# A change to a kernel

A Trainium2 kernel in raw Bass. Each change is traced through the code before it is run; then its result is given, and at the end why.

## The inputs

From the reference program:

~~~python
kernel_name = 'mk_sandwich_d2_jaxref_r8_311a29'
~~~

The reference program's inputs, by name, type and shape:

~~~text
L0_attn_x: float32 [1, 1024, 512]
L0_attn_Wq: float32 [512, 512]
L0_attn_Wkv: float32 [512, 256]
L0_attn_Wo: float32 [512, 512]
L0_attn_bo: float32 [512]
L0_ffn_gate_t: int32 [1792, 512]
L0_ffn_up_t: int32 [1792, 512]
L0_ffn_down_t: int32 [512, 1792]
L0_ffn_gate_s: float32 [1792]
L0_ffn_up_s: float32 [1792]
L0_ffn_down_s: float32 [512]
L1_ffn_gate_w: float32 [1376, 512]
L1_ffn_up_w: float32 [1376, 512]
L1_ffn_down_w: float32 [512, 1376]
L1_ffn_gate_a: float32 [16, 512]
L1_ffn_gate_b: float32 [1376, 16]
L1_ffn_up_a: float32 [16, 512]
L1_ffn_up_b: float32 [1376, 16]
L1_ffn_down_a: float32 [16, 1376]
L1_ffn_down_b: float32 [512, 16]
~~~

## The kernel

This version passes the check below. Parts that the changes do not touch are left out, as marked.

~~~python
from contextlib import ExitStack
import concourse.bass as bass
from concourse import mybir
P = 128
T, D = 1024, 512
NT, ND = T // P, D // P
H, G, HD = 32, 8, 16
REP = H // G
TERMS = ((0, 0), (0, 1), (1, 0), (1, 1), (0, 2), (2, 0))
QROWS = HD * len(TERMS)
MROWS = 3
RING = 3
LEAD = 6
UNITS = REP * (NT // 2) * 3
NEG = -1.0e30
LN_EPS = 1.0e-5
FF0, FF1, RANK = 1792, 1376, 16
N0, N1 = FF0 // P, -(-FF1 // P)
TAIL = FF1 - (N1 - 1) * P
FF1P = N1 * P
LAGS = D // 2 + 1
TOPK = 6
SENT = -3.0e38
# ... lines 24 to 31 stand in the diff
def row_tile(pos):
    return NT - 1 - (pos - LEAD) % NT
def unit(pos, h, c):
    before = sum(REP * len(chunks(row_tile(i))) for i in range(pos))
    return before + len(chunks(row_tile(pos))) * h + c
def chunks(qt):
    if qt < NT // 2:
        return [(0, (qt + 1) * P, True)]
    return [(0, D, False), (D, (qt + 1) * P, True)]
EARLY_UNITS = REP * len(chunks(row_tile(0)))
AHEAD_UNITS = UNITS + unit(LEAD, 0, 0)
class Chain:
    def __init__(self, engine, sem, base=0):
        self.engine, self.sem, self.n = engine, sem, base
    def later(self, instruction):
        self.n = self.n + 1
        instruction.then_inc(self.sem, 1)
    def settle(self):
        self.engine.wait_ge(self.sem, self.n)
    def __call__(self, instruction):
        self.later(instruction)
        self.settle()
def build(nc, x_in, Wq, Wkv, Wo, bo, gate_t, up_t, down_t, gate_s, up_s, down_s,
          gate_w, up_w, down_w, gate_a, gate_b, up_a, up_b, down_a, down_b, dft, power, inverse, out):
    with ExitStack() as ctx:
        def sb(name, shape, dt=F32):
            return ctx.enter_context(nc.sbuf_tensor(name, shape, dt))
        def sem(name):
            return ctx.enter_context(nc.semaphore(name))
# ... lines 61 to 64 left out
        def room(kib, shape, dt=F32):
            n = 1
            for k in shape:
                n *= k
            words = -(-n * (4 if dt in (F32, I32) else 2) // 4)
            start = int(kib * 256)
            assert start + words <= ARENA * 256
            v = arena[:, start:start + words]
            v = v if dt == F32 else v.bitcast(dt)
            names = "abcd"[:len(shape)]
            if len(shape) > 1:
                v = v.rearrange("p (" + " ".join(names) + ") -> p " + " ".join(names),
                                **{names[i]: shape[i] for i in range(len(shape))})
            return v
# ... lines 79 to 81 left out
        w0g = room(37, [ND, FF0], F16)
        w0u = room(51, [ND, FF0], F16)
# ... lines 84 to 89 left out
        osb = room(176, [T])
        recb = room(180, [T])
        ctxn = room(184, [T])
        vall = room(188, [NT, G, HD])
        junk = room(192, [REP, D], BF16)
        vcur = room(196, [NT, 32])
        strip = room(197, [D], BF16)
        wq = room(80, [ND, D])
        wkv = room(88, [ND, 2 * G * HD])
        wk = room(92, [ND, P])
        xnt = room(96, [ND, T])
        xn = room(152, [NT, D])
        prep_p = [room(at, [2, D]) for at in (28, 32, 128, 132)]
        prep_n = [room(at, [4, D], F16) for at in (192, 198, 112, 116)]
        row_late = room(172, [D])
        prep_pw = room(188.25, [FF1])
# ... lines 106 to 114 stand in the diff
        w1g = room(80, [2, ND, FF1], F16)
        w1u = room(101.5, [2, ND, FF1], F16)
        xt = room(123, [NCH, 2, ND, CH], F16)
        y = room(139, [SUB, D])
        u_sb = room(143, [2, CH])
        sg = room(145, [2, CH])
        hs = room(147, [2, CH])
        hid = room(149, [2, 2, CH], F16)
        top = room(151, [SUB, 8])
        wspec = room(152, [ND, CH])
        wback = room(152, [SUB, D])
        sqp = room(156, [2, 2, ND, CH], F16)
        wt = room(164, [2, ND, CH], F16)
        sq = room(168, [2, 2, CH])
        corr = room(172, [SUB, D + 2])
        expc = room(176.25, [SUB, D])
        nat = room(180.25, [2, SUB, 2, D], F16)
# ... lines 132 to 140 left out
        mv = sb("mv", [P, NT, 2])
        var = sb("var", [P, NT])
        rstd = sb("rstd", [P, NT])
        nw = sb("nw", [P, 3, NT])
# ... lines 145 to 151 left out
        ps = ctx.enter_context(nc.psum_tensor("ps", [P, 8, 512], F32))
        def s_bank(g, u):
            if isinstance(g, int) and EARLY_UNITS <= UNITS * g + u < AHEAD_UNITS:
                return ps[:, (UNITS * g + u) % 4, :]
            return ps[:, u % 2, :]
        st_bank = lambda n: ps[:, 2 + 2 * (n % 2):4 + 2 * (n % 2), :]
        o_bank = ps[:, 6:8, :]
# ... lines 159 to 168 left out
        piece0, res_ready, pieces_ready = sem("piece0"), sem("res_ready"), sem("pieces_ready")
        pieces_stored = [sem("pieces_stored0"), sem("pieces_stored1")]
        kt_loaded, qt_loaded, ones_ready = sem("kt_loaded"), sem("qt_loaded"), sem("ones_ready")
        s_ready, s_taken = sem("s_ready"), sem("s_taken")
        m3_ready, mt_ready, mt_stored, m_loaded = sem("m3_ready"), sem("mt_ready"), sem("mt_stored"), sem("m_loaded")
        st_ready, p_ready, masked, pv_done, vcur_ready = sem("st_ready"), sem("p_ready"), sem("masked"), sem("pv_done"), sem("vcur_ready")
        o_taken, den_stored, den_loaded = sem("o_taken"), sem("den_stored"), sem("den_loaded")
        rec_ready, rec_stored, rec_loaded = sem("rec_ready"), sem("rec_stored"), sem("rec_loaded")
        ctx_ready, ctx_stored, ctx_stored_last = sem("ctx_ready"), sem("ctx_stored"), sem("ctx_stored_last")
        out_done = sem("out_done")
        def rsqrt(link, n):
            v, r = var[:, 0:n], rstd[:, 0:n]
            link(nc.vector.tensor_scalar(r.bitcast(I32), v.bitcast(I32), -0.5, float(0x5F3759DF), ALU.mult, ALU.add))
            for _ in range(3):
                link(nc.vector.tensor_tensor(nw[:, 0, 0:n], r, r, ALU.mult))
                link(nc.vector.scalar_tensor_tensor(out=nw[:, 1, 0:n], in0=nw[:, 0, 0:n], scalar=-0.5, in1=v,
# ... lines 185 to 202 stand in the diff
        y_ready, y_free = sem("y_ready"), sem("y_free")
        tr_done = [sem(f"tr_done{j}") for j in range(4 * NCH)]
        nat_ready = sem("nat_ready")
        rows_loaded, late_row_loaded = sem("rows_loaded"), sem("late_row_loaded")
        scales0_loaded, scales0_ready = sem("scales0_loaded"), sem("scales0_ready")
        w0_cast = [sem(f"w0_cast{i}") for i in range(3)]
        w0_loaded = [sem(f"w0_loaded{i}") for i in range(3)]
        lora_added = sem("lora_added")
        lora_clear, lora_split, lora_stacked = sem("lora_clear"), sem("lora_split"), sem("lora_stacked")
        lora_w_loaded = [sem(f"lora_w_loaded{i}") for i in range(4)]
        lora_in, lora_ready, lora_taken = sem("lora_in"), sem("lora_ready"), sem("lora_taken")
        lora_stored = [sem(f"lora_stored{i}") for i in range(4)]
        prep_loaded = [sem(f"prep_loaded{b}") for b in range(4)]
        prep_done = sem("prep_done")
        prep_stored = [sem(f"prep_stored{b}") for b in range(4)]
        exps_ready, pw_stored, pw_loaded = sem("exps_ready"), sem("pw_stored"), sem("pw_loaded")
        prep_chain = sem("prep_chain")
# ... lines 220 to 226 stand in the diff
        f_ready, f_taken, sq_ready, sqh_ready, sqp_ready, c_ready = (
            sem("f_ready"), sem("f_taken"), sem("sq_ready"), sem("sqh_ready"), sem("sqp_ready"), sem("c_ready"))
        top_ready, e_ready = sem("top_ready"), sem("e_ready")
        corr_taken, b_ready, unfolded = sem("corr_taken"), sem("b_ready"), sem("unfolded")
        wf_ready, wf_taken, prod_ready, prodh_ready, prodp_ready = (
            sem("wf_ready"), sem("wf_taken"), sem("prod_ready"), sem("prodh_ready"), sem("prodp_ready"))
        f1_ready = sem("f1_ready")
        x_done, pick_done = sem("x_done"), sem("pick_done")
        w16_d = [dram("w0g_d", [FF0, D], F16), dram("w0u_d", [FF0, D], F16), dram("w0d_d", [D, FF0], BF16)]
        lora_d = dram("lora_d", [2, FF1, D])
        lorad_d = dram("lorad_d", [D, FF1])
        w1n_d = dram("w1n_d", [4, FF1, D], F16)
        w1dn_d = dram("w1dn_d", [2, D, FF1P], F16)
        pw_d = dram("pw_d", [FF1P])
        drow_d = dram("drow_d", [D])
        row_b = sb("row_b", [P, D], F32)
# ... lines 243 to 252 left out
        wsum = sb("wsum", [P, 8])
        rsum = sb("rsum", [P, 8])
        notdc = sb("notdc", [P, 1])
        NB = 2 * N1 + ND
        A_AT = (0, D, 2 * D)
        NA = 2 * D + FF1
        lora_a = room(112, [NA])
        lora_ares = room(122, [NA])
        lora_ap = room(37, [3, NA], BF16)
        lora_at = room(51.5, [NA], BF16)
        lora_bs = room(56.5, [NB, P], BF16)
        lora_bt = room(63, [NB, P], BF16)
        lora_b = room(69.5, [NB, RANK])
        lora_bres = room(71.25, [NB, RANK])
        lora_out = room(176, [4, D])
        lora_w = room(152, [4, D])
# ... lines 269 to 280 stand in the diff
            return 1, (n - FIRST1) // N1, (n - FIRST1) % N1
        def rows_of(n):
            layer, _, ht = place(n)
            return TAIL if layer and ht == N1 - 1 else P
        def is_last(n):
            layer, _, ht = place(n)
            return ht == (N0, N1)[layer] - 1
        def order_of(n):
            layer, c, _ = place(n)
            return NCH * layer + c
        def y_bank(k, i):
            return (6, 4)[k % 2] + i
        def height(m, n):
            return TAIL if m < 2 and n == N1 - 1 else P
        def sp_early(sp):
            sp.dma_start(sc0[:, 0, :], gate_s.rearrange("(n p) -> p n", p=P), allow_slow_non_contiguous=True).then_inc(scales0_loaded, 16)
            sp.dma_start(sc0[:, 1, :], up_s.rearrange("(n p) -> p n", p=P), allow_slow_non_contiguous=True).then_inc(scales0_loaded, 16)
            sp.dma_start(row_b[:, :], bo.rearrange("(a d) -> a d", a=1).broadcast_to([P, D])).then_inc(rows_loaded, 16)
# ... lines 299 to 305 stand in the diff
                sp.dma_start(lora_b[:, m * N1:(m + 1) * N1 - 1, :], b[0:full, :].rearrange("(n p) r -> p n r", p=P)).then_inc(lora_in, 16)
                sp.dma_start(lora_b[0:TAIL, (m + 1) * N1 - 1, :], b[full:FF1, :]).then_inc(lora_in, 16)
            sp.dma_start(lora_b[:, 2 * N1:NB, :], down_b.rearrange("(n p) r -> p n r", p=P)).then_inc(lora_in, 16)
            for at, a in zip(A_AT, (gate_a, up_a, down_a)):
                sp.dma_start(lora_a[0:RANK, at:at + a.shape[1]], a).then_inc(lora_in, 16)
        def sp_lora_stack(sp):
            sp.wait_ge(lora_split, 1)
            sp.dma_start_transpose(lora_bt[:, :, :], lora_bs.rearrange("p n c -> p (n c)")).then_inc(lora_stacked, 16)
            for t, (_, piece) in enumerate(TERMS):
                sp.dma_start(lora_at[RANK * t:RANK * (t + 1), :], lora_ap[0:RANK, piece, :]).then_inc(lora_stacked, 16)
        def lora_tile(w, m, n, j):
            if m < 2:
                return w[m][n * P:n * P + height(m, n), :]
            return w[2][n * P:(n + 1) * P, j * (FF1 // 4):(j + 1) * (FF1 // 4)]
        def sp_weights0(sp, i):
            sp.wait_ge(w0_cast[i], 16)
# ... lines 322 to 329 left out
        def hidden_store(sp, ht, then_load=None):
# ... lines 331 to 354 left out
            sp.dma_start_transpose(dst, w1n_d[i]).then_inc(w1_loaded[loaded], 16)
        def w1d_transposes(sp, n0, n1, loaded):
            for piece in range(2):
                sp.dma_start_transpose(w1d[:, piece, n0:n1, :], w1dn_d[piece, :, n0 * P:n1 * P]).then_inc(w1_loaded[loaded], 16)
        def sp_rest(sp):
            transposes(sp, "attn", 0)
            sp.wait_ge(o_ready, SUB * NCH)
            sp.dma_start(row_late, bo.rearrange("(a d) -> a d", a=1).broadcast_to([P, D])).then_inc(late_row_loaded, 16)
            transposes(sp, "attn", 1)
            transposes(sp, "attn", 2)
            sp.wait_ge(o_free, SUB * 3)
            sp.dma_start(row_b[:, :], down_s.rearrange("(a d) -> a d", a=1).broadcast_to([P, D])).then_inc(rows_loaded, 16)
            hidden_store(sp, 8, 10)
            hidden_store(sp, 9)
            hidden_store(sp, 10)
            sp.wait_ge(exps_ready, 1)
# ... lines 371 to 377 stand in the diff
            transposes(sp, "ffn", 0)
            w1_transpose(sp, w1g[:, 1], 1, 0)
            transposes(sp, "attn", 3)
            down_store(sp, 0)
            w1_transpose(sp, w1u[:, 0], 2, 1)
            down_store(sp, 1)
            transposes(sp, "lags", 0)
            transposes(sp, "ffn", 1)
            down_store(sp, 2)
            down_store(sp, 3)
            sp.wait_ge(f1_ready, 1)
            sp.dma_start(drow_d.rearrange("(n p) -> p n", p=P), f1[:, :], allow_slow_non_contiguous=True).then_inc(drow_stored, 16)
            sp.wait_ge(pd_stored, 16 * ND)
            w1_transpose(sp, w1u[:, 1], 3, 1)
            transposes(sp, "rolled", 0)
            sp.wait_ge(gu_ready, FIRST1)
# ... lines 394 to 401 left out
            sp.dma_start(row_b[:, :], drow_d.rearrange("(a d) -> a d", a=1).broadcast_to([P, D])).then_inc(drow_loaded, 16)
            transposes(sp, "ffn", 3)
            transposes(sp, "rolled", 2)
            transposes(sp, "lags", 3)
            out_store(sp, 0)
            transposes(sp, "rolled", 3)
            for c in range(1, NCH):
                out_store(sp, c)
            sp.wait_ge(out_done, 16 * NCH)
        W1D_CUT = 5
        def out_store(sp, c):
            sp.wait_ge(x_done, c + 1)
            sp.dma_start(out[0].rearrange("(t p) d -> p t d", p=P)[:, SUB * c:SUB * (c + 1), :],
                         x[:, SUB * c:SUB * (c + 1), :]).then_inc(out_done, 16)
        def moments(link):
            link.settle()
# ... lines 418 to 425 stand in the diff
                                                   ALU.subtract, ALU.mult))
            link.settle()
        def shifted(link, c, to, first=False):
            was = shift[:, SUB * c:SUB * (c + 1)]
            link(nc.vector.scalar_tensor_tensor(out=was if first else moved[:, :], in0=mv[:, 0:SUB, 0], scalar=-1.0, in1=rstd[:, 0:SUB],
                                                op0=ALU.mult, op1=ALU.mult))
            if not first:
                link(nc.vector.tensor_tensor(to, was, moved[:, :], ALU.add))
        def row_stats(link, of):
            for i in range(SUB):
                link.later(nc.vector.bn_stats(stats[:, i, :], of[:, i, :]))
        def added(link, c, first=False):
            for i in range(SUB):
                xi = x[:, SUB * c + i, :]
                link.later(nc.vector.scalar_tensor_tensor(out=xi, in0=y[:, i, :], scalar=rstd[:, i:i + 1], in1=xi,
                                                          op0=ALU.mult, op1=ALU.add))
# ... lines 442 to 444 left out
            link(nc.vector.tensor_scalar(rstd[:, 0:SUB], rstd[:, 0:SUB], XS, None, ALU.mult))
        def normalised_rows(link, c):
            normalised(link, x[:, SUB * c:SUB * (c + 1), :])
        def after_attention(dve, link, c):
            for i in range(SUB):
# ... lines 450 to 452 left out
                nc.vector.tensor_tensor(y[:, i, :], ps[:, OUT_BANK[c] + i, :], bias, ALU.add).then_inc(o_free, 1)
                dve.wait_ge(o_free, n + 1)
                link.later(nc.vector.bn_stats(stats[:, i, :], y[:, i, :]))
# ... lines 456 to 459 left out
        def scaled_rows(dve, link, k):
            for i in range(SUB):
                n = SUB * k + i
                dve.wait_ge(y_ready, n + 1)
                nc.vector.tensor_tensor(y[:, i, :], ps[:, y_bank(k, i), :], row_b[:, :], ALU.mult).then_inc(y_free, 1)
                dve.wait_ge(y_free, n + 1)
                link.later(nc.vector.bn_stats(stats[:, i, :], y[:, i, :]))
# ... lines 467 to 480 left out
            row_stats(link, y)
            moments(link)
            added(link, c)
            normalised_rows(link, c)
            pieces(dve, link, use_of("rolled", c))
        def last_norm(dve, link, c):
            dve.wait_ge(drow_loaded, 16)
            scaled_rows(dve, link, NCH + c)
            moments(link)
            shifted(link, c, moved[:, :])
            for i in range(SUB):
                link.later(nc.vector.tensor_scalar(y[:, i, :], y[:, i, :], rstd[:, i:i + 1], moved[:, i:i + 1], ALU.mult, ALU.add))
            link.settle()
            xc = x[:, SUB * c:SUB * (c + 1), :]
            nc.vector.tensor_tensor(xc, xc, y, ALU.add).then_inc(x_done, 1)
# ... lines 496 to 515 stand in the diff
            dve.wait_ge(unfolded, c + 1)
        def pieces(dve, link, use):
            if use > 1:
                dve.wait_ge(tr_done[use - 2], 16 * SUB)
            for i in range(SUB):
                link.later(nc.vector.tensor_copy(nat[:, use % 2, i, 0, :], y[:, i, :]))
            link.settle()
            for i in range(SUB):
                nc.vector.tensor_tensor(nat[:, use % 2, i, 1, :], y[:, i, :], nat[:, use % 2, i, 0, :], ALU.subtract).then_inc(nat_ready, 1)
            dve.wait_ge(nat_ready, SUB * (use + 1))
        def exponent(link, to, of, least):
            link(nc.vector.tensor_scalar(to.bitcast(I32), of.bitcast(I32), EXPONENT, None, ALU.bitwise_and))
            link(nc.vector.tensor_scalar(to, to, least, None, ALU.max))
        def inverse_of(link, to, of, shift):
            link(nc.vector.tensor_scalar(to.bitcast(I32), of.bitcast(I32), -1.0, float((254 + shift) << 23), ALU.mult, ALU.add))
        def lora_pieces(dve, link):
# ... lines 532 to 536 left out
            link.later(nc.vector.tensor_copy(p[:, :, slots[0][0], :], b))
            link(nc.vector.tensor_copy(ap[0], a))
            link.later(nc.vector.tensor_tensor(r, b, p[:, :, slots[0][0], :], ALU.subtract))
            link(nc.vector.tensor_tensor(ar, a, ap[0], ALU.subtract))
            link.later(nc.vector.tensor_copy(p[:, :, slots[1][0], :], r))
            link(nc.vector.tensor_copy(ap[1], ar))
            link.later(nc.vector.tensor_tensor(p[:, :, slots[2][0], :], r, p[:, :, slots[1][0], :], ALU.subtract))
            for piece in range(2):
                for t in slots[piece][1:]:
                    link.later(nc.vector.tensor_copy(p[:, :, t, :], p[:, :, slots[piece][0], :]))
            link.settle()
            nc.vector.tensor_tensor(ap[2], ar, ap[1], ALU.subtract).then_inc(lora_split, 1)
# ... lines 549 to 563 left out
        def hidden_tiles(dve, tiles):
            for ht in tiles:
# ... lines 566 to 576 left out
                for m in range(2):
                    chain.later(nc.vector.tensor_scalar(q[0:h, 2 * m, :], p[:, m, :], ie1[0:h, m, :], None, ALU.mult))
                chain.settle()
                for m in range(2):
                    nc.vector.scalar_tensor_tensor(out=q[0:h, 2 * m + 1, :], in0=p[:, m, :], scalar=ie1[0:h, m, :],
                                                   in1=q[0:h, 2 * m, :], op0=ALU.mult, op1=ALU.subtract).then_inc(prep_done, 1)
# ... lines 583 to 590 left out
        def prepare_down(dve, link, o):
            v, e, ie, high, low = prep_dp, f1[:, o:o + 1], ie1[:, 0, :], prep_dn[:, 0, 0:FF1], prep_dn[:, 1, 0:FF1]
# ... lines 593 to 602 left out
            link(nc.vector.tensor_scalar(high, v, ie, None, ALU.mult))
            nc.vector.scalar_tensor_tensor(out=low, in0=v, scalar=ie, in1=high, op0=ALU.mult, op1=ALU.subtract).then_inc(pd_done, 1)
# ... lines 605 to 607 left out
        def peaks(dve, link, c):
            if c == 0:
                link(nc.vector.memset(corr[:, :, D:D + 2], SENT))
            for i in range(SUB):
                k = SUB * c + i
                dve.wait_ge(c_ready, k + 1)
                cr, p = corr[:, i, :], ps[:, 2 + i, :]
                link.later(nc.vector.tensor_scalar(cr[:, 0:LAGS], p[:, 0:LAGS], 2.0 ** -14, None, ALU.mult))
                nc.vector.tensor_scalar(cr[:, LAGS:D], p[:, D - LAGS:0:-1], 2.0 ** -14, None, ALU.mult).then_inc(corr_taken, 1)
                link.settle()
# ... lines 618 to 635 left out
        def spectra(dve, link, c):
            dve.wait_ge(wf_taken, 2 * (c + 1))
            dve.wait_ge(sqp_ready, 2 * (c + 1))
            half = ND // 2
            t = y.rearrange("p i (a n) -> p (i a) n", a=2)
            for j in range(half):
                a, b = spec[c % 2][:, j, :], spec[c % 2][:, half + j, :]
                al, be = wspec[:, j, :], wspec[:, half + j, :]
                link.later(nc.vector.tensor_tensor(t[:, 0, :], a, al, ALU.mult))
                link.later(nc.vector.tensor_tensor(t[:, 1, :], b, be, ALU.mult))
                link.later(nc.vector.tensor_tensor(t[:, 2, :], a, be, ALU.mult))
                link.later(nc.vector.tensor_tensor(t[:, 3, :], b, al, ALU.mult))
                link.settle()
                if j == 0:
                    link.later(nc.vector.scalar_tensor_tensor(out=a, in0=t[:, 1, :], scalar=notdc[:, 0:1], in1=t[:, 0, :],
                                                              op0=ALU.mult, op1=ALU.add))
                    link(nc.vector.tensor_tensor(b, t[:, 2, :], t[:, 3, :], ALU.subtract))
                    nc.vector.tensor_copy(b[0:1, :], t[0:1, 1, :]).then_inc(prod_ready, 1)
                else:
                    link.later(nc.vector.tensor_tensor(a, t[:, 0, :], t[:, 1, :], ALU.add))
                    nc.vector.tensor_tensor(b, t[:, 2, :], t[:, 3, :], ALU.subtract).then_inc(prod_ready, 1)
                    link.settle()
                dve.wait_ge(prod_ready, half * c + j + 1)
# ... lines 659 to 708 left out
        def lora_take(act, k):
            m, n, _ = lora_jobs[k]
# ... lines 711 to 714 left out
            nc.scalar.copy(lora_out[0:h, k % 4, 0:w], ps[0:h, lora_bank(k), 0:w]).then_inc(lora_taken, 1)
# ... lines 716 to 727 left out
        def act_rest(act):
            act.wait_ge(scales0_ready, 1)
            for n in range(TILES):
                for c in range(NCH):
                    if n == ROWS_AT[c]:
                        spectrum_take(act, c)
                    if n == LAGS_AT[c]:
                        lag_terms(act, c)
                    if n == SPEC_AT[c]:
                        weight_spectrum_take(act, c)
                    if n == PROD_AT[c]:
                        product_high(act, c)
                    if n == BACK_AT[c]:
# ... lines 741 to 745 left out
        def act_tile(act, n):
            layer, _, ht = place(n)
# ... lines 748 to 752 left out
            nc.scalar.activation(sg[0:h, b, :], ps[0:h, b, 0:CH], ACT.Silu, scale=gate[0:h, ht:ht + 1]).then_inc(sg_ready, 1)
            nc.scalar.activation(u_sb[0:h, b, :], ps[0:h, b, CH:2 * CH], ACT.Copy, scale=up[0:h, ht:ht + 1]).then_inc(gu_free, 1)
# ... lines 755 to 760 left out
        def halves(bank):
            return ps[:, bank, :].rearrange("p (f n) -> p f n", f=2)
        def spectrum_take(act, c):
            if c >= 2:
                act.wait_ge(prodp_ready, 2 * (c - 1))
            for j in range(2):
# ... lines 767 to 773 left out
                nc.scalar.copy(sqp[:, c % 2, 0, 2 * j:2 * j + 2, :], sq[:, j]).then_inc(sqh_ready, 1)
# ... lines 775 to 791 left out
        def product_high(act, c):
            act.wait_ge(c_ready, SUB * (c + 1))
            for j in range(2):
                act.wait_ge(prod_ready, 2 * c + j + 1)
                nc.scalar.copy(sqp[:, c % 2, 0, j:ND:2, :], spec[c % 2][:, j:ND:2, :]).then_inc(prodh_ready, 1)
        def back_take(act, c):
            act.wait_ge(sums_ready, c + 1)
            for i in range(SUB):
                k = SUB * c + i
                act.wait_ge(b_ready, k + 1)
                nc.scalar.activation(wback[:, i, :], ps[:, 2 + i, :], ACT.Copy, scale=rsum[:, k:k + 1]).then_inc(back_taken, 1)
        def pool_lora(pool):
            for k, (m, n, j) in enumerate(lora_jobs):
# ... lines 805 to 807 left out
                nc.gpsimd.tensor_tensor(lora_out[0:h, k % 4, 0:w], lora_out[0:h, k % 4, 0:w], lora_w[0:h, k % 4, 0:w],
                                        ALU.add).then_inc(lora_added, 1)
        def pool_rest(pool):
            for n in range(TILES):
                for c in range(NCH):
                    if n == ROWS_AT[c]:
                        power_low(pool, c)
                    if n == PROD_AT[c]:
# ... lines 816 to 820 left out
        def power_low(pool, c):
            for j in range(2):
                pool.wait_ge(sqh_ready, 2 * c + j + 1)
                nc.gpsimd.tensor_tensor(sqp[:, c % 2, 1, 2 * j:2 * j + 2, :], sq[:, j], sqp[:, c % 2, 0, 2 * j:2 * j + 2, :],
                                        ALU.subtract).then_inc(sqp_ready, 1)
        def product_low(pool, c):
            for j in range(2):
                pool.wait_ge(prodh_ready, 2 * c + j + 1)
                nc.gpsimd.tensor_tensor(sqp[:, c % 2, 1, j:ND:2, :], spec[c % 2][:, j:ND:2, :], sqp[:, c % 2, 0, j:ND:2, :],
                                        ALU.subtract).then_inc(prodp_ready, 1)
# ... lines 831 to 838 left out
        def pool_low(pool, n):
            h, b = rows_of(n), n % 2
            pool.wait_ge(hi_ready, n + 1)
            nc.gpsimd.tensor_tensor(hid[0:h, 1, b, :], hs[0:h, b, :], hid[0:h, 0, b, :], ALU.subtract).then_inc(hid_ready, 1)
        TWO = ((0, 0), (0, 1))
        THREE = ((0, 0), (0, 1), (1, 0))
        def lora_job(pe, k, m, n, j):
# ... lines 846 to 851 left out
            nc.tensor.matmul(ps[0:h, lora_bank(k), 0:w], lora_bt[0:QROWS, m * N1 + n, 0:h],
                             lora_at[0:QROWS, A_AT[m] + j * w:A_AT[m] + (j + 1) * w], start=True, stop=True).then_inc(lora_ready, 1)
        OUT_BANK = (4, 6, 4, 2)
        def pe_rest(pe):
# ... lines 856 to 858 left out
            def out_rows(c, i, chunks_of_ctx):
                for kt in chunks_of_ctx:
                    last = nc.tensor.matmul(ps[:, OUT_BANK[c] + i, :], ctxt[:, kt, (SUB * c + i) * P:(SUB * c + i + 1) * P], wo[:, kt, :],
# ... lines 862 to 880 left out
            for n in range(TILES):
                for c in range(NCH):
                    if n == ROWS_AT[c]:
                        rows_spectrum(pe, c)
                    if n == CORR_AT[c]:
                        correlate(pe, c)
                    if n == SPEC_AT[c]:
                        weight_spectra(pe, c)
                    if n == BACK_AT[c]:
# ... lines 890 to 895 left out
        STAGES = sorted([(at[c], s, c) for s, at in enumerate((ROWS_AT, CORR_AT, SPEC_AT, BACK_AT)) for c in range(NCH)])
        def banks_free(pe, stage, c):
            at = [(s, k) for _, s, k in STAGES].index((stage, c))
            if at == 0:
                pe.wait_ge(o_free, SUB * 4)
            else:
                _, before, k = STAGES[at - 1]
                pe.wait_ge((sq_ready, corr_taken, wf_taken, back_taken)[before], 2 * (k + 1))
        def folded(ft):
            return [(n, kt) for n, (f, kt) in enumerate(FORWARD) if f == ft]
        def forward(pe, x_of, ready):
            for ft in range(ND):
                product(pe, ps[:, 2 + ft // 2, CH * (ft % 2):CH * (ft % 2 + 1)], lambda w, k: dft_sb[:, w, k[0], :],
                        lambda r, k: x_of[:, r, k[1], :], ready if ft % 2 else None, folded(ft))
        def rows_spectrum(pe, c):
            pe.wait_ge(tables_loaded, 48)
            pe.wait_ge(tr_done[use_of("ffn", c)], 16 * SUB)
            banks_free(pe, 0, c)
            forward(pe, xt[:, c], f_ready)
        def correlate(pe, c):
            pe.wait_ge(sqp_ready, 2 * (c + 1))
            banks_free(pe, 1, c)
            for i in range(SUB):
                product(pe, ps[:, 2 + i, 0:LAGS], lambda w, kt: sqp[:, c % 2, w, kt, i * P:(i + 1) * P],
                        lambda r, kt: pow_sb[:, r, kt, :], c_ready)
        def weight_spectra(pe, c):
            pe.wait_ge(tr_done[use_of("lags", c)], 16 * SUB)
# ... lines 923 to 934 stand in the diff
                    last = nc.tensor.matmul(to, lhs(w, kt), rhs(r, kt), start=(kt, w, r) == (parts[0], 0, 0),
                                            stop=(kt, w, r) == (parts[-1], 1, 0))
            if ready:
                last.then_inc(ready, 1)
        def pe_hidden(pe, n):
            layer, c, ht = place(n)
            h, b = rows_of(n), n % 2
            if ht == 0:
                pe.wait_ge(tr_done[use_of(("attn", "rolled")[layer], c)], 16 * SUB)
            if n == FIRST1:
                pe.wait_ge(w1_loaded[0], 32)
                pe.wait_ge(w1_loaded[1], 32)
            if n >= 2:
                pe.wait_ge(gu_free, n - 1)
                pe.wait_ge(sg_ready, n - 1)
            terms = (TWO, THREE)[layer]
            for o in range(2):
                w = ((lambda p: w0g, lambda p: w0u), (lambda p: w1g[:, p], lambda p: w1u[:, p]))[layer][o]
                for kt in range(ND):
                    for t in terms:
                        last = nc.tensor.matmul(ps[0:h, b, CH * o:CH * (o + 1)], w(t[0])[:, kt, ht * P:ht * P + h], xt[:, c, t[1], kt, :],
                                                start=(kt, t) == (0, terms[0]), stop=(kt, t) == (ND - 1, terms[-1]))
            last.then_inc(gu_ready, 1)
        def pe_down(pe, n):
# ... lines 959 to 971 left out
            for i in range(SUB):
                for t in terms:
                    down = (w0d, w1d[:, t[1]])[layer]
                    last = nc.tensor.matmul(ps[:, y_bank(k, i), :], hid[0:h, t[0], b, i * P:(i + 1) * P], down[0:h, ht, :],
# ... lines 976 to 989 left out
        def load_q(sp, g):
            for s, (qp, _) in enumerate(TERMS):
# ... lines 992 to 1020 left out
        def ctx_store(sp, g, upper, stored=None):
# ... lines 1022 to 1025 left out
        def sp_group(sp, g, shape, upper=0, w0=None):
# ... lines 1027 to 1071 left out
        def row_max(dve, g, pos, first):
            qt = row_tile(pos)
            for h in range(REP):
                for c, (k0, k1, diagonal) in enumerate(chunks(qt)):
# ... lines 1076 to 1078 left out
                    if diagonal:
                        to = mx[:, h, qt:qt + 1] if c == 0 else mx2[:, h, qt - NT // 2:qt - NT // 2 + 1]
# ... lines 1081 to 1085 left out
                        nc.vector.tensor_tensor_reduce(
                            out=junk[:, h, 0:w], in0=s_bank(g, u)[:, 0:w], in1=strip[:, D - w:D], scale=1.0, scalar=3.0 * NEG,
                            op0=ALU.add, op1=ALU.max, accum_out=to).then_inc(s_taken, 1)
# ... lines 1089 to 1091 left out
        def max_pieces(dve, g):
            dve.wait_ge(s_taken, UNITS * (g + 1))
            n = Chain(dve, max_chain, 4 * g)
            half = NT // 2
            n(nc.vector.tensor_tensor(mx[:, :, half:NT], mx[:, :, half:NT], mx2[:, :, :], ALU.max))
# ... lines 1097 to 1100 left out
            n(nc.vector.scalar_tensor_tensor(out=mr[:, :, :], in0=mx[:, :, :], scalar=-1.0, in1=p3[:, 0],
                                             op0=ALU.mult, op1=ALU.subtract))
            n(nc.vector.tensor_copy(p3[:, 1], mr[:, :, :]))
            nc.vector.tensor_tensor(p3[:, 2], mr[:, :, :], p3[:, 1], ALU.subtract).then_inc(m3_ready, 1)
# ... lines 1105 to 1116 left out
        def dve_group(dve, g, shape):
            for kt in range(NT):
                to = ahead(g, kt, shape)
                if to:
                    row_max(dve, *to, False)
                    if to[1] == NT - 1:
                        max_pieces(dve, to[0])
# ... lines 1124 to 1142 left out
        def scores(pe, g, pos, h, c, first):
            qt = row_tile(pos)
            u = unit(pos, h, c)
            k0, k1, _ = chunks(qt)[c]
# ... lines 1147 to 1185 left out
        def pe_group(pe, g, shape):
            pe.wait_ge(m_loaded, 16 * (g + 1))
            for kt in range(NT):
                to = ahead(g, kt, shape)
                halves = 2 if kt < NT // 2 else 1
                for slot in range(REP * halves):
                    h, half = divmod(slot, halves)
                    if to:
                        scores(pe, *to, h, half, False)
                    scores_t(pe, g, kt, h, half if halves == 2 else 1, shape)
# ... lines 1196 to 1203 left out
        def _(sp):
            for half in range(2):
                sp.dma_start(x[:, 4 * half:4 * half + 4, :], x_in[0].rearrange("(t p) d -> p t d", p=P)[:, 4 * half:4 * half + 4, :]).then_inc(x_loaded[half], 16)
            sp.dma_start(wkv, Wkv.rearrange("(c p) n -> p c n", p=P)).then_inc(wkv_loaded, 16)
            sp.dma_start(wq, Wq.rearrange("(c p) n -> p c n", p=P)).then_inc(wq_loaded, 16)
            for upper in range(2):
                half = slice(upper * D // 2, (upper + 1) * D // 2)
                sp.dma_start(wo[upper * P // 2:(upper + 1) * P // 2, :, :],
                             Wo[half, :].rearrange("(c p) n -> p c n", p=P // 2)).then_inc(wo_loaded, 16)
# ... lines 1213 to 1215 left out
            for j in range(1 + ND):
# ... lines 1217 to 1220 left out
                if j == 0:
                    sp.wait_ge(pieces_stored[0], 48)
                    for s, (_, kp) in enumerate(TERMS):
# ... lines 1224 to 1255 left out
        def _(pool):
# ... lines 1257 to 1279 left out
        def _(dve):
            link = Chain(dve, dve_chain)
            link.later(nc.vector.memset(m3[:, :], 0.0))
# ... lines 1283 to 1286 left out
            for t in range(NT):
                if t == 4:
                    dve.wait_ge(x_loaded[1], 16)
                link.later(nc.vector.bn_stats(stats[:, t, :], x[:, t, :]))
            link.settle()
            for t in range(NT):
                link.later(nc.vector.bn_aggr(mv[:, t, :], stats[:, t, :]))
            link.settle()
            link(nc.vector.tensor_scalar(var[:, :], mv[:, :, 1], LN_EPS, None, ALU.add))
            rsqrt(link, NT)
            for t in range(NT):
                nc.vector.tensor_scalar(xn[:, t, :], x[:, t, :], mv[:, t, 0:1], rstd[:, t:t + 1],
                                        ALU.subtract, ALU.mult).then_inc(xn_ready, 1)
            lora_pieces(dve, link)
            for j in range(1 + ND):
# ... lines 1302 to 1306 left out
                nc.vector.tensor_tensor(res[:, b, :], ps[:, 2 + 2 * b:4 + 2 * b, :].rearrange("p b n -> p (b n)"), pc[0][:, b, :],
                                        ALU.subtract).then_inc(res_ready, 1)
                dve.wait_ge(res_ready, j + 1)
                link(nc.vector.tensor_copy(pc[1][:, b, :], res[:, b, :]))
                nc.vector.tensor_tensor(pc[2][:, b, :], res[:, b, :], pc[1][:, b, :], ALU.subtract).then_inc(pieces_ready, 1)
# ... lines 1312 to 1330 left out
        def _(act):
# ... lines 1332 to 1334 left out
            for t in range(NT):
                act.wait_ge(xnt_psum, t + 1)
                nc.scalar.copy(xnt[:, :, t * P:(t + 1) * P],
                               ps[:, t, :].rearrange("p (c q) -> p c q", c=ND)).then_inc(xnt_ready, 1)
            for j in range(1 + ND):
# ... lines 1340 to 1346 left out
                nc.scalar.copy(pc[0][:, b, :], ps[:, 2 + 2 * b:4 + 2 * b, :].rearrange("p b n -> p (b n)")).then_inc(piece0, 1)
                if j == 0:
                    act.wait_ge(v_psum, 1)
                    nc.scalar.copy(vall[:, :, :, :].rearrange("p t g d -> p (t g d)"),
                                   ps[:, 6:8, :].rearrange("p b n -> p (b n)")).then_inc(v_ready, 1)
# ... lines 1352 to 1362 left out
        def _(pe):
            pe.wait_ge(ident_ready, 1)
            for t in range(NT):
                pe.wait_ge(xn_ready, t + 1)
                for c in range(ND):
                    last = nc.tensor.transpose(ps[:, t, c * P:(c + 1) * P], xn[:, t, c * P:(c + 1) * P], ident[:, :])
# ... lines 1369 to 1372 left out
            def project(j, weights, between):
                for half in range(2):
                    for c in range(ND):
                        last = nc.tensor.matmul(ps[:, 2 + 2 * (j % 2) + half, :], weights(c), xnt[:, c, half * 512:(half + 1) * 512],
                                                start=c == 0, stop=c == ND - 1)
                        if (half, c) == (1, ND - 1):
                            last.then_inc(proj_psum, 1)
                        between(half * ND + c)
# ... lines 1381 to 1387 left out
            for t in range(NT):
                for c in range(ND):
                    last = nc.tensor.matmul(ps[:, 6 + t // 4, (t % 4) * P:(t % 4 + 1) * P], xnt[:, c, t * P:(t + 1) * P],
# ... lines 1391 to 1411 left out
                while done * left < len(LORA_LATE) * (i + 1):
                    k = LORA_LATE[done]
                    lora_job(pe, k, *lora_jobs[k])
                    done += 1
            pe.wait_ge(lora_taken, len(lora_jobs))
            pe.wait_ge(s_taken, AHEAD_UNITS)
            pe.wait_ge(ones_ready, 1)
            for_groups(pe, pe_group)
            weighted(pe, G - 1, NT - 1, 0, 1)
            pe_rest(pe)
def tables():
    import numpy as np
    n, half = np.arange(D), D // 2
    def angle(a, b):
        return 2 * np.pi * (np.outer(a, b) % D) / D
    def in_pieces(a):
# ... lines 1428 to 1443 stand in the diff
_INS = ["L0_attn_x", "L0_attn_Wq", "L0_attn_Wkv", "L0_attn_Wo", "L0_attn_bo",
        "L0_ffn_gate_t", "L0_ffn_up_t", "L0_ffn_down_t", "L0_ffn_gate_s", "L0_ffn_up_s", "L0_ffn_down_s",
        "L1_ffn_gate_w", "L1_ffn_up_w", "L1_ffn_down_w", "L1_ffn_gate_a", "L1_ffn_gate_b",
        "L1_ffn_up_a", "L1_ffn_up_b", "L1_ffn_down_a", "L1_ffn_down_b"]
_OUTS = [((1, T, D), "float32")]
def kernel(**inputs):
    import numpy as _np
    import concourse.bacc as _bacc
    from concourse import mybir as _mybir
    from concourse.bass_utils import run_bass_kernel_spmd as _run
    nc = _bacc.Bacc("TRN2", target_bir_lowering=False, num_devices=1)
    arrays, args = {}, []
    def give(name, a):
        arrays[name] = a
        args.append(nc.dram_tensor(name, a.shape, _mybir.dt.from_np(a.dtype), kind="ExternalInput").ap())
    for name in _INS:
        give(f"in_{name}_dram", _np.ascontiguousarray(inputs[name]))
    for name, a in zip(("dft", "power", "inverse"), tables()):
# ... lines 1462 to 1467 left out
~~~

## The check

Each version is built for the chip and then run in the instruction-level simulator with its race detector on. The run must end, and the outputs must be finite and agree with the reference within bounds. A version can fail by a data race, a semaphore race, a deadlock, NaN or inf, wrong values, a read of memory that it has not written, or a refusal by the build. The simulator fills memory that was never written with NaN and refuses most reads of bytes that still belong to an earlier tile.

## Change 1, to the kernel above

~~~diff
--- before.py
+++ after.py
@@ -24,8 +24,8 @@
 PICKED = 3.0e38
 NCH, SUB = 4, 2
 CH = T // NCH
-FORWARD = ((0, 0), (0, 1), (1, 2), (2, 0), (2, 1), (3, 3))
-BACK = (((0, 0), (2, D // 2), 0, D // 2), ((1, D), D // 2, P), ((3, D + P), D // 2 + P, P))
+FORWARD = ((0, 0), (0, 1), (1, 2), (1, 3), (2, 0), (2, 1), (3, 2), (3, 3))
+BACK = (((0, 0), (2, D // 2), 0), ((1, D), (3, D + D // 2), D // 2))
 F32, F16, BF16, I32 = mybir.dt.float32, mybir.dt.float16, mybir.dt.bfloat16, mybir.dt.int32
 ALU = mybir.AluOpType
 ACT = mybir.ActivationFunctionType
@@ -106,9 +106,9 @@
         prep_dp = room(193.625, [FF1])
         prep_dn = room(117.5, [2, FF1P], F16)
         dft_sb = room(16, [2, len(FORWARD), P], F16)
-        inv_sb = room(19, [2, D + D // 2], F16)
-        pow_sb = room(22, [2, ND, LAGS], F16)
-        odd = room(26.25, [SUB, D // 2])
+        pow_sb = room(20, [2, ND, LAGS], F16)
+        inv_sb = [room(24.25, [2 * D], F16), room(199, [2 * D], F16)]
+        high = room(26.25, [SUB, D // 2])
         picked = room(26.25, [D + 2])
         spec = [room(28.5, [ND, CH]), room(32.5, [ND, CH])]
         w1d = room(37, [2, N1, D], F16)
@@ -185,18 +185,6 @@
                                                     op0=ALU.mult, op1=ALU.mult))
                 link(nc.vector.scalar_tensor_tensor(out=r, in0=nw[:, 1, 0:n], scalar=1.5, in1=r,
                                                     op0=ALU.add, op1=ALU.mult))
-        def rsqrt_by_column(link, n):
-            v, r = var[:, 0:n], rstd[:, 0:n]
-            link(nc.vector.tensor_scalar(r.bitcast(I32), v.bitcast(I32), -0.5, float(0x5F3759DF - 0x40000000 - 0x400000), ALU.mult, ALU.add))
-            for _ in range(3):
-                for i in range(n):
-                    link.later(nc.vector.tensor_scalar(nw[:, 0, i:i + 1], r[:, i:i + 1], v[:, i:i + 1], r[:, i:i + 1],
-                                                       ALU.mult, ALU.mult))
-                link.settle()
-                for i in range(n):
-                    link.later(nc.vector.tensor_scalar(r[:, i:i + 1], nw[:, 0, i:i + 1], 1.5, r[:, i:i + 1],
-                                                       ALU.add, ALU.mult))
-                link.settle()
         XS, WS, TS = 2.0 ** 10, 2.0 ** 8, 2.0 ** 10
         EXPONENT = 0x7F800000
         o_ready, o_free = sem("o_ready"), sem("o_free")
@@ -220,7 +208,7 @@
         pd_loaded, pd_done, pd_stored = sem("pd_loaded"), sem("pd_done"), sem("pd_stored")
         drow_stored, drow_loaded = sem("drow_stored"), sem("drow_loaded")
         w1_loaded = [sem(f"w1_loaded{i}") for i in range(4)]
-        tables_loaded = sem("tables_loaded")
+        tables_loaded, inverse_loaded = sem("tables_loaded"), sem("inverse_loaded")
         sums_ready, back_taken = sem("sums_ready"), sem("back_taken")
         gu_ready, gu_free, sg_ready, hs_ready, hi_ready, hid_ready, down_done = (
             sem("gu_ready"), sem("gu_free"), sem("sg_ready"), sem("hs_ready"), sem("hi_ready"), sem("hid_ready"), sem("down_done"))
@@ -269,12 +257,12 @@
         lora_jobs = [(m, n, 0) for m in range(2) for n in range(N1)] + [(2, n, j) for n in range(ND) for j in range(4)]
         TILES = NCH * (N0 + N1)
         FIRST1 = NCH * N0
-        ROWS_AT = (26, 45, 64, 76)
-        CORR_AT = (28, 49, 65, 77)
-        LAGS_AT = (30, 53, 66, 78)
-        SPEC_AT = (39, 59, 71, 82)
-        PROD_AT = (43, 61, 73, 84)
-        BACK_AT = (47, 62, 74, 86)
+        ROWS_AT = (26, 46, 66, 77)
+        CORR_AT = (28, 49, 68, 78)
+        LAGS_AT = (33, 56, 69, 81)
+        SPEC_AT = (40, 61, 73, 85)
+        PROD_AT = (45, 63, 75, 87)
+        BACK_AT = (48, 65, 76, 88)
         def place(n):
             if n < FIRST1:
                 return 0, n // N0, n % N0
@@ -299,7 +287,6 @@
         def sp_tables(sp):
             sp.dma_start(dft_sb, dft.rearrange("i (c p) n -> p i c n", p=P)).then_inc(tables_loaded, 16)
             sp.dma_start(pow_sb, power.rearrange("i (c p) n -> p i c n", p=P)).then_inc(tables_loaded, 16)
-            sp.dma_start(inv_sb, inverse.rearrange("i p n -> p i n")).then_inc(tables_loaded, 16)
         def sp_lora(sp):
             full = (N1 - 1) * P
             for m, b in enumerate((gate_b, up_b)):
@@ -371,7 +358,9 @@
             sp.dma_start(pw_d.rearrange("(n p) -> p n", p=P), pw1[:, :], allow_slow_non_contiguous=True).then_inc(pw_stored, 16)
             for b in range(4):
                 sp.wait_ge(prep_stored[b], 16 * len(range(b, N1, 4)))
+            sp.dma_start(inv_sb[0], inverse[0]).then_inc(tables_loaded, 16)
             down_load(sp, 0)
+            sp.dma_start(inv_sb[1], inverse[1]).then_inc(inverse_loaded, 16)
             sp.wait_ge(pw_stored, 16)
             sp.dma_start(prep_pw[:, :], pw_d[0:FF1].rearrange("(a n) -> a n", a=1).broadcast_to([P, FF1])).then_inc(pw_loaded, 16)
             w1_transpose(sp, w1g[:, 0], 0, 0)
@@ -418,8 +407,8 @@
             for i in range(SUB):
                 link.later(nc.vector.bn_aggr(mv[:, i, :], stats[:, i, :]))
             link.settle()
-            link(nc.vector.tensor_scalar(var[:, 0:SUB], mv[:, 0:SUB, 1], LN_EPS, -0.5, ALU.add, ALU.mult))
-            rsqrt_by_column(link, SUB)
+            link(nc.vector.tensor_scalar(var[:, 0:SUB], mv[:, 0:SUB, 1], LN_EPS, None, ALU.add))
+            rsqrt(link, SUB)
         def normalised(link, of):
             for i in range(SUB):
                 link.later(nc.vector.tensor_scalar(y[:, i, :], of[:, i, :], mv[:, i, 0:1], rstd[:, i:i + 1],
@@ -496,20 +485,13 @@
             dve.wait_ge(x_done, c + 1)
         H2 = D // 2
         def fold(link):
-            low, high = y[:, :, 0:H2], y[:, :, H2:D]
-            link.later(nc.vector.tensor_tensor(odd, low, high, ALU.subtract))
+            low, top_half = y[:, :, 0:H2], y[:, :, H2:D]
+            link(nc.vector.tensor_copy(high, top_half))
+            link(nc.vector.tensor_tensor(top_half, low, high, ALU.subtract))
             link(nc.vector.tensor_tensor(low, low, high, ALU.add))
-            rising, falling = odd[:, :, 1:P], odd[:, :, H2 - 1:P:-1]
-            link.later(nc.vector.tensor_tensor(y[:, :, H2 + 1:H2 + P], rising, falling, ALU.subtract))
-            link.later(nc.vector.tensor_tensor(y[:, :, H2 + P:D - 1], rising, falling, ALU.add))
-            link(nc.vector.tensor_copy(y[:, :, H2:D:H2 - 1], odd[:, :, 0:H2:P]))
         def unfold(dve, link, c):
-            z = wback
             dve.wait_ge(back_taken, SUB * (c + 1))
-            even, cosine, sine = z[:, :, 0:H2], z[:, :, H2 + 1:H2 + P], z[:, :, H2 + P:D - 1]
-            link.later(nc.vector.tensor_tensor(odd[:, :, 1:P], cosine, sine, ALU.add))
-            link.later(nc.vector.tensor_tensor(odd[:, :, H2 - 1:P:-1], sine, cosine, ALU.subtract))
-            link(nc.vector.tensor_copy(odd[:, :, 0:H2:P], z[:, :, H2:D:H2 - 1]))
+            even, odd = wback[:, :, 0:H2], wback[:, :, H2:D]
             link.later(nc.vector.tensor_tensor(y[:, :, 0:H2], even, odd, ALU.add))
             nc.vector.tensor_tensor(y[:, :, H2:D], even, odd, ALU.subtract).then_inc(unfolded, 1)
             link.settle()
@@ -923,12 +905,13 @@
             banks_free(pe, 2, c)
             forward(pe, wt, wf_ready)
         def back(pe, c):
+            pe.wait_ge(inverse_loaded, 16)
             pe.wait_ge(prodp_ready, 2 * (c + 1))
             banks_free(pe, 3, c)
             for i in range(SUB):
-                for *parts, to, width in BACK:
-                    product(pe, ps[:, 2 + i, to:to + width], lambda w, k: sqp[:, c % 2, w, k[0], i * P:(i + 1) * P],
-                            lambda r, k: inv_sb[:, r, k[1]:k[1] + width], b_ready if to + width == D else None, parts)
+                for *parts, to in BACK:
+                    product(pe, ps[:, 2 + i, to:to + D // 2], lambda w, k: sqp[:, c % 2, w, k[0], i * P:(i + 1) * P],
+                            lambda r, k: inv_sb[r][:, k[1]:k[1] + D // 2], b_ready if to else None, parts)
         def product(pe, to, lhs, rhs, ready, parts=range(ND)):
             for kt in parts:
                 for w, r in THREE:
@@ -1428,16 +1411,16 @@
         high = a.astype(np.float16)
         return np.stack([high, (a - high).astype(np.float16)])
     even, odd = 2 * np.arange(P), 2 * np.arange(P) + 1
-    low, rising, falling = n[:half], n[:P], n[1:P + 1]
+    low = n[:half]
     cosines, sines = np.cos(angle(low, even)), np.sin(angle(low, even))
     sines[:, 0] = np.cos(angle(low, [half]))[:, 0]
-    forward = np.concatenate([cosines, np.cos(angle(rising, odd)), sines, np.sin(angle(falling, odd))], 0)
+    forward = np.concatenate([cosines, np.cos(angle(low, odd)), sines, np.sin(angle(low, odd))], 0)
     twice = np.where(even == 0, 1.0, 2.0)[:, None] / D
     nyquist = np.cos(angle([half], n))[0] / D
     power = [twice * np.cos(angle(even, n)), 2.0 / D * np.cos(angle(odd, n))]
     power = np.concatenate(power + [2.0 / D * np.cos(angle(even, n)), power[1]], 0)
     back = np.concatenate([twice * np.cos(angle(even, low)), -2.0 / D * np.sin(angle(even, low)),
-                           2.0 / D * np.cos(angle(odd, rising)), -2.0 / D * np.sin(angle(odd, falling))], 1)
+                           2.0 / D * np.cos(angle(odd, low)), -2.0 / D * np.sin(angle(odd, low))], 1)
     power[half] = nyquist
     back[0, half:D] = nyquist[:half]
     return in_pieces(forward * 2.0 ** 10), in_pieces(power[:, :LAGS] * 2.0 ** 18), in_pieces(back * 2.0 ** 18)
~~~

### Trace

1. The hunks in order.
- `FORWARD` goes from six entries to eight, and `BACK` becomes two groups of half a row.
- `dft_sb` grows, `pow_sb` moves to 20, `inv_sb` becomes two rooms at 24.25 and 199, and `odd` becomes `high`.
- `rsqrt_by_column` is removed.
- `inverse_loaded` is a new semaphore.
- All six `*_AT` tuples change.
- The `inv_sb` load leaves `sp_tables`, and two loads enter `sp_rest` around `down_load(sp, 0)`.
- `moments` calls `rsqrt` on a plain variance.
- `fold` and `unfold` are rewritten.
- `back` waits on `inverse_loaded` and reads `inv_sb[r]`.
- `tables()` builds wider matrices.

2. Shapes of the tables. `forward` stacks four blocks of 256x128, so 1024 rows. `"i (c p) n -> p i c n"` gives c = 8, which is `len(FORWARD)`. `back` joins four 128x256 blocks into 128x1024; `inverse[0]` is [128, 1024] and `room(.., [2 * D], F16)` is [128, 1024]. All shapes agree.

3. Addresses, in KiB per partition.
- `dft_sb`: 2·8·128·2 = 4096 B, 16 to 20.
- `pow_sb`: 2·4·257·2 = 4112 B, 20 to 24.016.
- `inv_sb[0]`: 2048 B, 24.25 to 26.25.
- `high`: 2·256·4 = 2048 B, 26.25 to 28.25. `picked` (2056 B) ends at 28.258, below `spec` at 28.5.
- `inv_sb[1]`: 199 to 201. `prep_dp` starts at 193.625 and holds 1376·4 = 5504 B = 5.375 KiB, so it ends exactly at 199.

The arena already holds `prep_n[1]` up to 202, so 201 is in bounds.

4. Does `inv_sb[1]` land on live data of `prep_n[1]` (198 to 202)? Its load follows `sp.wait_ge(prep_stored[b], 16 * len(range(b, N1, 4)))` for all four b. For b = 1 the tiles are 1, 5 and 9, giving 48. Those stores read `prep_n`, and the DVE writes precede the stores. N1 = 11 tiles are all covered, so no later `hidden_tiles` write reaches 198 to 202. Closed by that wait.

5. Does `inv_sb[0]` meet an older user? 24.25 to 26.016 was inside the old `pow_sb`, filled by `sp_tables`. The new load comes later, after `sp.wait_ge(o_ready, SUB * NCH)` (8, every attention output projection) and the `prep_stored` waits. `prep_p[0]` begins at 28. The earlier occupants of 16 to 28 are in left-out lines; the printed rooms show no conflict.

6. Semaphore counts. `tables_loaded` gets dft 16, pow 16 and `inv_sb[0]` 16, total 48, and `pe.wait_ge(tables_loaded, 48)` takes the full sum. A partial fill cannot pass, matching the Trainium skill's DMA page on waiting for the full increment. `inverse_loaded` has one DMA and a wait for 16. No wait can be met by a different increment.

7. Could waiting for 48 in `rows_spectrum` hang, now that the third load sits late in SP's stream? The next wait there is `tr_done[use_of("ffn", c)]`, and `transposes(sp, "ffn", 0)` is issued still later on SP. PE therefore already had to wait for SP to pass this point. `inverse_loaded` is also issued before that transpose, and `back(0)` is at tile 48. No new cycle comes from the loads.

8. `fold`: copy `high` <- top half, settled; top half <- low - high, settled; low <- low + high, exactly in place. `high` is not assigned inside `fold`, so it names the room; `prepare_down` has its own local of that name. Even bins need x[n]+x[n+256] and odd bins x[n]-x[n+256], n = 0..255. `FORWARD` sends (0,0),(0,1),(2,0),(2,1) to the sums and (1,2),(1,3),(3,2),(3,3) to the differences, with `angle(low, odd)` over 256 rows. Values correct. VectorE operands are all SBUF fp32 over full partitions, so the start quadrants agree.

9. `back`: group 0 uses chunk 0 with columns 0:256 and chunk 2 with 256:512; group 1 uses chunk 1 with 512:768 and chunk 3 with 768:1024. The concatenation order is cos even, sin even, cos odd, sin odd. `back[0, half:D]` still replaces the zero sine row. `b_ready if to else None` increments once per i, at to = 256, matching `b_ready, k + 1`. Group 0 is finished before group 1's `start` clears bits in the same bank; the skill's PSUM page says only bits are cleared, so group 0's sums survive.

10. `unfold`: `back_taken >= SUB * (c + 1)` precedes reads of `wback`; y gets even + odd and even - odd. That is the right inverse, and no scratch is left to race.

11. `rsqrt(link, 2)`: var = variance + eps; nw0 = r·r, nw1 = -0.5·nw0·v, r = (nw1 + 1.5)·r, three times, each settled. The removed form carried -0.5 inside var, with the magic constant shifted by 0x40000000 + 0x400000, so results are equivalent. The printed readers after `moments` use `mv` and `rstd`, not `var`.

12. Schedule order. The PE stages sort to R0 26, C0 28, S0 40, R1 46, B0 48, C1 49, S1 61, B1 65, R2 66, C2 68, S2 73, B2 76, R3 77, C3 78, S3 85, B3 88. The old order is the same, so `banks_free` has the same predecessors. ACT's sequence also keeps its order: 26, 33, 40, 45, 46, 48, 56, 61, 63, 65, 66, 69, 73, 75, 76, 77, 81, 85, 87, 88.

13. Layer 1 chunks start at tiles 56, 67, 78, 89 and need `rolled` c. `BACK_AT` is 48, 65, 76, 88, each earlier than its chunk. Satisfied on PE.

14. Can a later correlation or lag stage deadlock through y banks? k = 5 (tile 67) reuses k = 3's banks, and k = 6 (tile 78) reuses k = 4's. C2 moves from 65 to 68 and L2 from 66 to 69, past tile 67; L3 moves from 78 to 81, past 78. If DVE held `y_free` of k = 3 behind lags 2, PE's down for 67 would wait on ACT reaching 69. If it held k = 4 behind lags 3, ACT would have to reach 81. The DVE order and the lag of `pe_down` are in left-out lines, so neither cycle is established. L1 at 56 precedes ACT's own tile 56 if stages come first, as the printed PE loop suggests.

15. Other ACT interleaving: L0 at 33 falls inside chunk 2 (28 to 41), whose banks k = 0 were freed before `ffn` 0, a condition of R0. S0 at 40 needs lags 0, which on ACT needs only the stage at 33. Closed.

16. Weighing. Arithmetic, shapes, addresses and semaphore sums all close. The riskiest new access is the `inv_sb[1]` load over `prep_n[1]`, closed by the `prep_stored` waits; on the PE side `pe.wait_ge(inverse_loaded, 16)` closes the read. The remaining doubt is a deadlock from the later lag stages, which no printed line shows. The forecast is a pass.

Verdict before the run: it passes the check (chance of passing: 82 in 100).

### Result

The version passed the check.

## Why change 1 passed

A near version deadlocked:

~~~text
DeadlockException: Deadlock detected!
simulate(): machine quiescent with 15 timeline(s) still parked — deadlock:
  The program has branches, so an instruction said to be still to come may never run.
  Core 0: PE is stuck at I-8323 (EventSemaphore, just before kernel.py:917): tables_loaded (Sem218) is 32 and must be >= 48. Everything found on this core that adds to it has run; SP
~~~

From that version to this one:

~~~diff
--- before.py
+++ after.py
@@ -359,4 +359,5 @@
             for b in range(4):
                 sp.wait_ge(prep_stored[b], 16 * len(range(b, N1, 4)))
+            sp.dma_start(inv_sb[0], inverse[0]).then_inc(tables_loaded, 16)
             down_load(sp, 0)
             sp.dma_start(inv_sb[1], inverse[1]).then_inc(inverse_loaded, 16)
~~~

The place most easily broken is the count on `tables_loaded`. Change 1 takes the `inv_sb` load out of `sp_tables`, which leaves two DMAs there, `dft_sb` and `pow_sb`, worth 16 each. `rows_spectrum` still holds `pe.wait_ge(tables_loaded, 48)`. The line that keeps the sum right is `sp.dma_start(inv_sb[0], inverse[0]).then_inc(tables_loaded, 16)` in `sp_rest`, before `down_load(sp, 0)`.

The near version lacks exactly that line. Its message says so in numbers: PE is stuck at an EventSemaphore because "tables_loaded (Sem218) is 32 and must be >= 48", and "Everything found on this core that adds to it has run". Two loads give 32, no third exists, and the wait can never be met.

The deciding rule is plain counting from the code, confirmed by the message: the increments issued must reach the constant waited for. In the kernel before the change, the third 16 came from the single `inv_sb` load in `sp_tables`.

The same line also fills `inv_sb[0]`, which `back` reads through `inv_sb[r]`. The wait for the full 48 in `rows_spectrum` comes earlier on PE than `back`, so it covers that read. The other half is covered by `pe.wait_ge(inverse_loaded, 16)`.

On a chip. No chip run of this version is shown, and a pass in the simulator leaves that open.

The trace in hindsight. The forecast was right. Step 6 decided it: three DMAs of 16 make 48, the number waited for, and the near run shows 32 without the third. Step 7 rightly asked whether the late load could hang PE; the run ended.

Step 14 rested on left-out lines about the order on DVE and in `pe_down`; the pass settles that no deadlock arises there. Step 5 left the earlier occupants of 16 to 28 to left-out lines; the pass shows no conflict in the simulator. The ranking named the `inv_sb[1]` load as riskiest, while the near version broke on the `inv_sb[0]` load, which step 6 had counted.

To carry over. When a change moves or splits a load that increments a shared semaphore, add up every remaining increment and compare the sum with each constant waited for.
